# Broadcast of the C rows over partitions in the Mamba block: operand format, selector, buffers and semaphores reworked

A Trainium2 kernel in raw Bass, reviewed for correctness before it was run.

## The reference

~~~python
import numpy as np
import jax
import jax.numpy as jnp
def _softmax(x, axis=-1):
    return jax.nn.softmax(x, axis=axis)
def _gelu(x):
    return jax.nn.gelu(x, approximate=True)
def _silu(x):
    return jax.nn.silu(x)
def _sigmoid(x):
    return jax.nn.sigmoid(x)
def _layernorm(x, axis=-1, eps=1e-05):
    m = jnp.mean(x, axis=axis, keepdims=True)
    v = jnp.var(x, axis=axis, keepdims=True)
    return (x - m) / jnp.sqrt(v + eps)
def _scatter_add(tgt, idx, src, axis=0):
    return tgt.at[idx].add(src)
def _segment_sum(src, seg, n):
    return jax.ops.segment_sum(src, seg, n)
kernel_name = 'mk_seq_postln_d1_jaxref_r8_ec8872'
def setup_inputs(seed: int=0):
    np.random.seed(seed)
    _w = jnp.asarray
    def _L0_attn_setup():
        import jax, jax.numpy as jnp
        from jax import lax
        import numpy as np
        D_MODEL, D_INNER, D_STATE, D_CONV, DT_RANK = (256, 512, 16, 4, 128)
        B, L = (2, 128)
        key = jax.random.key(seed)
        ks = jax.random.split(key, 10)
        s = 0.02
        x = jax.random.normal(ks[0], (B, L, D_MODEL), jnp.float32)
        W_in = jax.random.normal(ks[1], (2 * D_INNER, D_MODEL), jnp.float32) * s
        conv_w = jax.random.normal(ks[2], (D_INNER, D_CONV), jnp.float32) * s
        conv_b = jax.random.normal(ks[3], (D_INNER,), jnp.float32) * s
        W_x = jax.random.normal(ks[4], (DT_RANK + 2 * D_STATE, D_INNER), jnp.float32) * s
        W_dt = jax.random.normal(ks[5], (D_INNER, DT_RANK), jnp.float32) * s
        b_dt = jax.random.normal(ks[6], (D_INNER,), jnp.float32) * s
        A_log = jnp.log(jnp.broadcast_to(jnp.arange(1, D_STATE + 1, dtype=jnp.float32), (D_INNER, D_STATE)))
        Dp = jnp.ones((D_INNER,), jnp.float32)
        W_out = jax.random.normal(ks[7], (D_MODEL, D_INNER), jnp.float32) * s
        return {'x': x, 'W_in': W_in, 'conv_w': conv_w, 'conv_b': conv_b, 'W_x': W_x, 'W_dt': W_dt, 'b_dt': b_dt, 'A_log': A_log, 'Dp': Dp, 'W_out': W_out}
    _L0_attn_in = _L0_attn_setup()
    def _L0_ffn_setup():
        import jax, jax.numpy as jnp
        import numpy as np
        H = 256
        NH = 16
        NOPE = 128
        ROPE = 64
        VD = 128
        QHD = NOPE + ROPE
        E = 16
        I = 176
        TOPK = 4
        NSH = 2
        SHI = I * NSH
        EPS = 1e-06
        B, S = (2, 128)
        def rmsnorm(x, w):
            return x * jax.lax.rsqrt(jnp.mean(x * x, axis=-1, keepdims=True) + EPS) * w
        key = jax.random.key(seed)
        ks = jax.random.split(key, 12)
        sd = lambda fan_in: 1.0 / np.sqrt(fan_in)
        return {'hidden_states': jax.random.normal(ks[0], (B, S, H), jnp.float32), 'positions': jnp.broadcast_to(jnp.arange(S, dtype=jnp.int32), (B, S)), 'ln1_w': jnp.ones((H,), jnp.float32), 'ln2_w': jnp.ones((H,), jnp.float32), 'q_w': jax.random.normal(ks[1], (NH * QHD, H), jnp.float32) * sd(H), 'kv_w': jax.random.normal(ks[2], (NH * (NOPE + VD) + ROPE, H), jnp.float32) * sd(H), 'o_w': jax.random.normal(ks[3], (H, NH * VD), jnp.float32) * sd(NH * VD), 'gate_w': jax.random.normal(ks[4], (E, H), jnp.float32) * sd(H), 'w1': jax.random.normal(ks[5], (E, 2 * I, H), jnp.float32) * sd(H), 'w2': jax.random.normal(ks[6], (E, H, I), jnp.float32) * sd(I), 'sh_gu_w': jax.random.normal(ks[7], (2 * SHI, H), jnp.float32) * sd(H), 'sh_down_w': jax.random.normal(ks[8], (H, SHI), jnp.float32) * sd(SHI)}
    _L0_ffn_in = _L0_ffn_setup()
    _d = {'L0_attn_x': _L0_attn_in['x'], 'L0_attn_W_in': _L0_attn_in['W_in'], 'L0_attn_conv_w': _L0_attn_in['conv_w'], 'L0_attn_conv_b': _L0_attn_in['conv_b'], 'L0_attn_W_x': _L0_attn_in['W_x'], 'L0_attn_W_dt': _L0_attn_in['W_dt'], 'L0_attn_b_dt': _L0_attn_in['b_dt'], 'L0_attn_A_log': _L0_attn_in['A_log'], 'L0_attn_Dp': _L0_attn_in['Dp'], 'L0_attn_W_out': _L0_attn_in['W_out'], 'L0_ffn_positions': _L0_ffn_in['positions'], 'L0_ffn_ln1_w': _L0_ffn_in['ln1_w'], 'L0_ffn_ln2_w': _L0_ffn_in['ln2_w'], 'L0_ffn_q_w': _L0_ffn_in['q_w'], 'L0_ffn_kv_w': _L0_ffn_in['kv_w'], 'L0_ffn_o_w': _L0_ffn_in['o_w'], 'L0_ffn_gate_w': _L0_ffn_in['gate_w'], 'L0_ffn_w1': _L0_ffn_in['w1'], 'L0_ffn_w2': _L0_ffn_in['w2'], 'L0_ffn_sh_gu_w': _L0_ffn_in['sh_gu_w'], 'L0_ffn_sh_down_w': _L0_ffn_in['sh_down_w']}
    _x0 = _d['L0_attn_x']
    _d['L0_attn_x'] = jax.random.normal(jax.random.fold_in(jax.random.key(seed), 1), (4, 256, 256), dtype=_x0.dtype)
    del _x0
    return _d
def reference(L0_attn_x, L0_attn_W_in, L0_attn_conv_w, L0_attn_conv_b, L0_attn_W_x, L0_attn_W_dt, L0_attn_b_dt, L0_attn_A_log, L0_attn_Dp, L0_attn_W_out, L0_ffn_positions, L0_ffn_ln1_w, L0_ffn_ln2_w, L0_ffn_q_w, L0_ffn_kv_w, L0_ffn_o_w, L0_ffn_gate_w, L0_ffn_w1, L0_ffn_w2, L0_ffn_sh_gu_w, L0_ffn_sh_down_w):
    def _L0_attn_ref(x, W_in, conv_w, conv_b, W_x, W_dt, b_dt, A_log, Dp, W_out):
        import jax, jax.numpy as jnp
        from jax import lax
        import numpy as np
        D_MODEL, D_INNER, D_STATE, D_CONV, DT_RANK = (256, 512, 16, 4, 128)
        B, L = (2, 128)
        b, l, _ = x.shape
        d_inner, d_state = A_log.shape
        dt_rank = W_dt.shape[1]
        d_conv = conv_w.shape[1]
        xz = jnp.einsum('bld,ed->ble', x, W_in)
        xp, z = jnp.split(xz, 2, axis=-1)
        xpad = jnp.pad(xp, ((0, 0), (d_conv - 1, 0), (0, 0)))
        xc = conv_b + sum((xpad[:, k:k + l, :] * conv_w[:, k] for k in range(d_conv)))
        xc = jax.nn.silu(xc)
        dbc = jnp.einsum('ble,fe->blf', xc, W_x)
        dt = dbc[..., :dt_rank]
        Bm = dbc[..., dt_rank:dt_rank + d_state]
        Cm = dbc[..., dt_rank + d_state:]
        delta = jax.nn.softplus(jnp.einsum('blr,er->ble', dt, W_dt) + b_dt)
        A = -jnp.exp(A_log)
        dA = jnp.exp(delta[..., None] * A)
        dBx = delta[..., None] * Bm[:, :, None, :] * xc[..., None]
        def step(h, inp):
            dA_t, dBx_t = inp
            h = dA_t * h + dBx_t
            return (h, h)
        h0 = jnp.zeros((b, d_inner, d_state), x.dtype)
        _, hs = lax.scan(step, h0, (jnp.swapaxes(dA, 0, 1), jnp.swapaxes(dBx, 0, 1)))
        hs = jnp.swapaxes(hs, 0, 1)
        y = jnp.einsum('bles,bls->ble', hs, Cm) + xc * Dp
        y = y * jax.nn.silu(z)
        return jnp.einsum('ble,de->bld', y, W_out)
    def _L0_ffn_ref(hidden_states, positions, ln1_w, ln2_w, q_w, kv_w, o_w, gate_w, w1, w2, sh_gu_w, sh_down_w):
        import jax, jax.numpy as jnp
        import numpy as np
        H = 256
        NH = 16
        NOPE = 128
        ROPE = 64
        VD = 128
        QHD = NOPE + ROPE
        E = 16
        I = 176
        TOPK = 4
        NSH = 2
        SHI = I * NSH
        EPS = 1e-06
        B, S = (2, 128)
        def rmsnorm(x, w):
            return x * jax.lax.rsqrt(jnp.mean(x * x, axis=-1, keepdims=True) + EPS) * w
        b, s, h = hidden_states.shape
        x = rmsnorm(hidden_states, ln1_w)
        q = jnp.einsum('bsh,dh->bsd', x, q_w).reshape(b, s, NH, QHD)[..., :NOPE]
        kv = jnp.einsum('bsh,dh->bsd', x, kv_w)
        k = kv[..., :NH * NOPE].reshape(b, s, NH, NOPE)
        v = kv[..., NH * NOPE:NH * (NOPE + VD)].reshape(b, s, NH, VD)
        scale = QHD ** (-0.5)
        scores = jnp.einsum('bqnd,bknd->bnqk', q, k) * scale
        causal = jnp.tril(jnp.ones((s, s), bool))
        scores = jnp.where(causal, scores, -1000000000.0)
        p = jax.nn.softmax(scores, axis=-1)
        attn = jnp.einsum('bnqk,bknd->bqnd', p, v).reshape(b, s, NH * VD)
        attn_out = jnp.einsum('bsd,hd->bsh', attn, o_w)
        hid = hidden_states + attn_out
        x2 = rmsnorm(hid, ln2_w).reshape(-1, h)
        logits = x2 @ gate_w.T
        probs = jax.nn.softmax(logits, axis=-1)
        top_w, top_i = jax.lax.top_k(probs, TOPK)
        top_w = top_w / jnp.sum(top_w, axis=-1, keepdims=True)
        wfull = jnp.sum(jax.nn.one_hot(top_i, E, dtype=x2.dtype) * top_w[..., None], axis=1)
        gu = jnp.einsum('th,eih->tei', x2, w1)
        g, u = (gu[..., :I], gu[..., I:])
        act = jax.nn.silu(g) * u
        down = jnp.einsum('tei,ehi->teh', act, w2)
        routed = jnp.einsum('te,teh->th', wfull, down)
        sgu = x2 @ sh_gu_w.T
        sg, su = (sgu[..., :SHI], sgu[..., SHI:])
        shared = jax.nn.silu(sg) * su @ sh_down_w.T
        return hid + (routed + shared).reshape(b, s, h)
    x = L0_attn_x
    x = _layernorm(x + _L0_attn_ref(x, L0_attn_W_in, L0_attn_conv_w, L0_attn_conv_b, L0_attn_W_x, L0_attn_W_dt, L0_attn_b_dt, L0_attn_A_log, L0_attn_Dp, L0_attn_W_out), axis=-1)
    x = _layernorm(x + _L0_ffn_ref(x, L0_ffn_positions, L0_ffn_ln1_w, L0_ffn_ln2_w, L0_ffn_q_w, L0_ffn_kv_w, L0_ffn_o_w, L0_ffn_gate_w, L0_ffn_w1, L0_ffn_w2, L0_ffn_sh_gu_w, L0_ffn_sh_down_w), axis=-1)
    return x
_drawn_inputs = setup_inputs
def setup_inputs(seed=0):
    import zlib
    import numpy as np
    out = dict(_drawn_inputs(seed))
    spreads = {'L0_attn_Dp': (1.0, 0.6), 'L0_ffn_ln1_w': (1.0, 0.2), 'L0_ffn_ln2_w': (1.0, 0.2)}
    factors = {'L0_attn_W_in': 8.0,
     'L0_attn_conv_w': 8.0,
     'L0_attn_conv_b': 8.0,
     'L0_attn_W_x': 8.0,
     'L0_attn_W_dt': 8.0,
     'L0_attn_b_dt': 8.0,
     'L0_attn_A_log': 8.0,
     'L0_attn_W_out': 8.0}
    for name, (base, spread) in spreads.items():
        noise = np.random.default_rng([zlib.crc32(name.encode()), seed]).standard_normal(out[name].shape)
        drawn = base * np.exp(spread * noise) if base else spread * noise
        out[name] = jnp.asarray(drawn.astype(out[name].dtype))
    for name, factor in factors.items():
        out[name] = (out[name] * factor).astype(out[name].dtype)
    return out
~~~

## The kernel before

This version passed the check below.

Parts that the change does not touch are left out, as marked.

~~~python
from contextlib import ExitStack
import numpy as np
import concourse.bass as bass
from concourse import mybir
F32 = mybir.dt.float32
F32R = mybir.dt.float32r
BF16 = mybir.dt.bfloat16
ALU = mybir.AluOpType
ACT = mybir.ActivationFunctionType
AX = mybir.AxisListType
P = 128
BATCH, SEQ, D = 4, 256, 256
T = BATCH * SEQ
TT = T // P
DC = D // P
HALF = T // 2
E_IN = 512
EC = E_IN // P
NS = 16
NTAP = 4
DT_RANK = 128
CH = NTAP + 3 + NS
NH, HD, ROPE = 16, 128, 64
QSCALE = float(HD + ROPE) ** -0.5
GH = 4
NG = NH // GH
PACK = 1024
NE, EI, TOPK, NSH = 16, 176, 4, 2
SHI = NSH * EI
SH_TILES = (SHI + P - 1) // P
NM_R = NE * EI // P
NM = SH_TILES + NM_R
GM = 5
NMG = NM // GM
FPACK = 3 * D
LN_EPS, RMS_EPS = 1e-5, 1e-6
MASKED = -1.0e30
def banks(ps, first, n=1):
    return ps[:, first:first + n, :].rearrange("p b n -> p (b n)")
PHASES = 4
RING = 8
UNITS = PHASES * NS
UNIT = 2 * HALF
B_BUFS = C_BUFS = 3
SHARED = (2 * GH * PACK + EC * BATCH * (SEQ + NTAP - 1) + 4 * EC * T + NS * P // 2 + (B_BUFS + C_BUFS) * HALF
          + RING * UNIT)
TURN_AT = (4, 6, 18, 20, 22, 24)
OUT_AT = (36, 44, 52, 56)
PACK_AFTER = (42, 44, 46, 50)
STATS_BEHIND, VARIANCES_AFTER, ROOTS_AFTER, NEWTON_AFTER = 7, 52, 54, 55
SCALE_AFTER = (58, 58, 60, 60)
class Space:
    def __init__(self, nc, keep):
        with ExitStack() as ctx:
            def sb(name, shape, dt=F32):
                return ctx.enter_context(nc.sbuf_tensor(f"m_{name}", shape, dt))
            self.first = sb("first", [P, 2, GH * PACK])
            self.xpad = sb("xpad", [P, EC, BATCH, SEQ + NTAP - 1])
            self.conv, self.xc, self.delta, self.du = (sb(n, [P, EC, T]) for n in ("conv", "xc", "delta", "du"))
            self.sel = sb("sel", [P, NS, P], BF16)
            self.c_sb = sb("c_sb", [P, C_BUFS, HALF])
            self.b_sb = sb("b_sb", [P, B_BUFS, HALF])
            self.ring = sb("ring", [P, RING, UNIT])
        with ExitStack() as ctx:
            def parts(name, shape):
                return [ctx.enter_context(nc.sbuf_tensor(f"a_{name}{part}", shape, F32R)) for part in "hl"]
            def sb(name, shape):
                return ctx.enter_context(nc.sbuf_tensor(f"a_{name}", shape, F32))
            self.w = parts("w", [P, GH, PACK])
            ol = ctx.enter_context(nc.sbuf_tensor("a_ol", [P, GH, T], F32R))
            sb("gap0", [P, EC * BATCH * (NTAP - 1)])
            self.o = ctx.enter_context(nc.sbuf_tensor("a_oh", [P, GH, T], F32R)), ol
# ... lines 73 to 78 left out
        with ExitStack() as ctx:
            def sb(name, shape, dt=F32):
                return ctx.enter_context(nc.sbuf_tensor(f"e_{name}", shape, dt))
# ... lines 82 to 96 left out
class Rows:
    BANK = ((0, 4), (5, 0))
    def __init__(self, nc, ctx, keep, ps, space):
        def sem(n):
            return ctx.enter_context(nc.semaphore(f"rows_{n}"))
# ... lines 102 to 113 left out
    def high(self, act, half, c):
        act.wait_ge(self.turned, 2 * half + c + 1)
        self.nc.scalar.activation(self.hi[:, c, half * HALF:(half + 1) * HALF], self.ps[:, self.BANK[half][c], :],
                                  ACT.Copy, scale=self.keep["ln1"][:, c:c + 1]).then_inc(self.hi_done, 1)
    def low(self, dve, half, c):
        toks = slice(half * HALF, (half + 1) * HALF)
        dve.wait_ge(self.hi_done, 2 * half + c + 1)
        self.nc.vector.scalar_tensor_tensor(out=self.lo[:, c, toks], in0=self.ps[:, self.BANK[half][c], :],
                                            scalar=self.keep["ln1"][:, c:c + 1], in1=self.hi[:, c, toks].bitcast(F32),
                                            op0=ALU.mult, op1=ALU.subtract).then_inc(self.lo_done, 1)
def mamba_block(nc, ctx, d, keep, ps, space, rows):
    def sb(name, shape, dt=F32):
        return ctx.enter_context(nc.sbuf_tensor(name, shape, dt))
    def sem(name):
        return ctx.enter_context(nc.semaphore(name))
    x1, hid, ident, stats = keep["x1"], keep["hid"], keep["ident"], keep["stats"]
    wh, wl = space.first[:, 0, :], space.first[:, 1, :]
    xT = wh[:, 0:DC * T].rearrange("p (c t) -> p c t", c=DC)
    w_in = wh[:, DC * T:DC * (T + 2 * E_IN)].rearrange("p (c e) -> p c e", c=DC)
    w_x = wl[:, 0:EC * 2 * P].rearrange("p (c n) -> p c n", c=EC)
    dt = wl[:, EC * 2 * P:EC * 2 * P + T]
    w_dt = wl[:, EC * 2 * P + T:EC * 2 * P + T + E_IN]
    w_out = space.fifth.rearrange("p (c n) -> p c n", c=EC)
    chan = sb("m_chan", [P, EC, CH])
    negA = sb("m_negA", [P, EC, NS])
    xpad, conv, xc, delta, du = space.xpad, space.conv, space.xc, space.delta, space.du
    z = xpad[:].rearrange("p c b t -> p c (b t)")[:, :, 0:T]
    bcp = space.rest[:, 0:T // 2].bitcast(BF16)
    dp_diag = space.rest[:, T // 2:T // 2 + EC * P].rearrange("p (c n) -> p c n", c=EC)
    b_T = space.rest[:, T // 2 + EC * P:T // 2 + EC * P + TT * NS].rearrange("p (i s) -> p i s", i=TT)
    sel, b_sb, c_sb = space.sel, space.b_sb, space.c_sb
    bc_rows = wl[0:2 * NS, 0:T]
    ring = space.ring
    DA_BANK, IN_BANK, Y_BANK, TURN_BANK, C_BANK = 4, 6, 2, 0, 1
    def decay_of(n):
        if n % 2 == 0:
            return banks(ps, DA_BANK, 2)
        k = n // 2 % 2
        if n < UNITS // 2:
            return wh[:, k * UNIT:(k + 1) * UNIT]
        return wl[:, (2 + k) * UNIT:(3 + k) * UNIT]
    def du_T(half, i):
        at = (2 - 2 * half) * UNIT + i * E_IN
        return wl[:, at:at + E_IN]
    def bank_of(k):
        return Y_BANK if k == 1 else TURN_BANK
    PROD_MOVES = UNITS // 2 + 4
    def prod_of(n, i):
        k = n // 2 % 2
        if n < PROD_MOVES:
            at = (2 + k) * UNIT + i * 2 * P
            return wh[:, at:at + 2 * P]
        return delta[:, 2 * k + i // 2, i % 2 * 2 * P:(i % 2 + 1) * 2 * P]
    spa, spl, spu, spt = (ring[:, 2 * i:2 * i + 2, :] for i in range(4))
    bcr = du[:, 0, :]
    yT = conv
    ld_chan, ld_x0, ld_x1, ld_w0, ld_w1, ld_w2, ld_wx, ld_wdt, ld_wo = (
        sem(f"m_ld_{n}") for n in ("chan", "x0", "x1", "w0", "w1", "w2", "wx", "wdt", "wo"))
    pads_ready = sem("m_pads_ready")
    sel_zero, sel_ready = sem("m_sel_zero"), sem("m_sel_ready")
    pair_ready, pair_free = sem("m_pair_ready"), sem("m_pair_free")
    conv_step = sem("m_conv_step")
    xc_ready = sem("m_xc_ready")
    dt_ready, dt_sb_ready = sem("m_dt_ready"), sem("m_dt_sb_ready")
    bc_ready, bc_part, bc_rest = sem("m_bc_ready"), sem("m_bc_part"), sem("m_bc_rest")
    abs_ready, e_ready = sem("m_abs_ready"), sem("m_e_ready")
    u_ready, l_ready, t_ready = sem("m_u_ready"), sem("m_l_ready"), sem("m_t_ready")
    rt_ready, delta_ready, du_ready = sem("m_rt_ready"), sem("m_delta_ready"), sem("m_du_ready")
    a_exp, a_ready = sem("m_a_exp"), sem("m_a_ready")
    dp_ready = sem("m_dp_ready")
    ld_xt = sem("m_ld_xt")
    rows_ready, rows_stored = sem("m_rows_ready"), sem("m_rows_stored")
# ... lines 186 to 204 left out
    def pair_banks(r):
        return banks(ps, 2 * (r % 2 if r < DELTA0 else r % 4), 2)
    def phase(n):
        return n // NS
    def by_vector(n):
# ... lines 210 to 212 left out
    def pool_below(n):
        return n - vector_below(n)
    def halves(ph):
        half = ph // 2
        return slice(half * HALF, (half + 1) * HALF)
# ... lines 218 to 223 left out
    LATE_BANK = {4: 0, 5: 5, 6: 6, 7: 7}
    N_OUT = len(OUT_AT)
# ... lines 226 to 230 left out
    bc_dram = nc.dram_tensor("bc", (2 * NS, T), F32, kind="Internal").ap()
    conv_b, b_dt, d_p = ([chan[:, c, NTAP + k:NTAP + k + 1] for c in range(EC)] for k in range(3))
    def sync(sp):
# ... lines 234 to 246 left out
        def load_b(n):
            k = n // 2
            if k >= B_BUFS:
                sp.wait_ge(dbx_ready, k - B_BUFS + 1)
            sp.dma_start(b_sb[:, k % B_BUFS, :], bc_dram[n % NS:n % NS + 1, halves(phase(n))].to_broadcast([P, HALF])
                         ).then_inc(ld_b[k % B_BUFS], 16)
        def load_c(n):
            k = pool_below(n)
            if k >= C_BUFS:
                sp.wait_ge(hcp_ready, k - C_BUFS + 1)
            row = NS + n % NS
            sp.dma_start(c_sb[:, k % C_BUFS, :], bc_dram[row:row + 1, halves(phase(n))].to_broadcast([P, HALF])
                         ).then_inc(ld_c[k % C_BUFS], 16)
        sp.wait_ge(rows_ready, 1)
        sp.dma_start(bc_dram, bc_rows).then_inc(rows_stored, 16)
        sp.wait_ge(rows_stored, 16)
        load_b(0)
        load_b(2)
        load_c(0)
        for n in range(0, UNITS, 2):
            if n + 4 < UNITS:
                load_b(n + 4)
            for m in (n + 1, n + 2):
                if m < UNITS and not by_vector(m):
                    load_c(m)
    def gpsimd(pool):
        nc.gpsimd.memset(xpad[:, :, :, 0:NTAP - 1], 0.0).then_inc(pads_ready, 1)
        nc.gpsimd.memset(sel[:], 0.0).then_inc(sel_zero, 1)
        pool.wait_ge(sel_zero, 1)
        for n, q in enumerate((0, 2, 3)):
            if n:
                pool.wait_ge(sel_ready, n)
            v = sel[32 * q:32 * q + 32, :, :]
            nc.gpsimd.affine_select(out=v, in_=v, compare_op=ALU.not_equal, fill=1.0, base=-NS,
                                    pattern=[[-1, NS], [0, P]], channel_multiplier=1
                                    ).then_inc(sel_ready, 1)
        pool.wait_ge(sel_ready, 3)
        mask, identb = keep["mask"], keep["identb"]
        nc.gpsimd.memset(identb[:], 0.0).then_inc(att_zero, 1)
        nc.gpsimd.memset(mask[:], 0.0).then_inc(att_zero, 1)
        pool.wait_ge(att_zero, 2)
        nc.gpsimd.affine_select(out=identb[:], in_=identb[:], compare_op=ALU.not_equal, fill=1.0, base=0,
                                pattern=[[-1, P]], channel_multiplier=1).then_inc(att_shaped, 1)
        for at in (0, 2 * P):
            nc.gpsimd.affine_select(out=mask[:, at:at + P], in_=mask[:, at:at + P], compare_op=ALU.is_ge,
                                    fill=MASKED, base=0, pattern=[[-1, P]], channel_multiplier=1
                                    ).then_inc(att_shaped, 1)
        pool.wait_ge(att_shaped, 3)
        def unit_in(n):
            ph, k = phase(n), n // 2
            pool.wait_ge(ld_b[k % B_BUFS], 16 * (k // B_BUFS + 1))
            if n == 2:
                pool.wait_ge(dbx_ready, 1)
            if n >= RING:
                pool.wait_ge(summed, 2 * (n - RING + 1))
            nc.gpsimd.tensor_tensor(
                split(slot(n)), du[:, pair_of(ph):pair_of(ph) + 2, halves(ph)],
                b_sb[:, k % B_BUFS:k % B_BUFS + 1, :].to_broadcast([P, 2, HALF]), ALU.mult).then_inc(dbx_ready, 1)
        def times_c(n):
            k = pool_below(n)
            pool.wait_ge(ld_c[k % C_BUFS], 16 * (k // C_BUFS + 1))
            pool.wait_ge(scan_done, n + 1)
            nc.gpsimd.tensor_tensor(
# ... lines 310 to 318 left out
        for j in range(GH):
# ... lines 320 to 324 left out
            nc.gpsimd.tensor_tensor(space.w[1][:, j, :], keep["raw"][:, j, :], space.w[0][:, j, :].bitcast(F32),
                                    ALU.subtract).then_inc(w_done, 1)
        for half in range(2):
            pool.wait_ge(turned, 2 * half + 2)
            pool.wait_ge(newton, 4 * half + 4)
            for i in range(half * TT // 2, (half + 1) * TT // 2):
                nc.gpsimd.tensor_scalar(x1[:, i, :], hid[:, i, :], stats[:, i, 0:1], norm[:, 1, 0, i:i + 1],
                                        ALU.subtract, ALU.mult).then_inc(kept, 1)
        pool.wait_ge(kept, TT)
        nc.gpsimd.tensor_copy(hid[:], x1[:]).then_inc(hid_ready, 1)
    def tensor(pe):
        def pair(r, steps):
            if r >= Z0:
                pe.wait_ge(pair_free, r - 3)
            elif r == DELTA0 + 3:
                pe.wait_ge(bc_rest, 1)
                pe.wait_ge(rows_ready, 1)
            elif 2 <= r < DELTA0 + 2:
                pe.wait_ge(pair_free, r - 1)
            for th in range(2):
                if r == 0 and th == 1:
                    pe.wait_ge(ld_x1, 16)
                for k, (lhs, rhs) in enumerate(steps):
                    mm = nc.tensor.matmul(pair_banks(r)[:, th * HALF:(th + 1) * HALF], lhs,
                                          rhs[:, th * HALF:(th + 1) * HALF], start=(k == 0), stop=(k == len(steps) - 1))
            mm.then_inc(pair_ready, 1)
        def project_in(r, c):
            pair(r, [(w_in[:, k, c * P:(c + 1) * P], xT[:, k, :]) for k in range(DC)])
        def broadcast_c(n):
            if n > 1:
                pe.wait_ge(hc_ready, vector_below(n))
            nc.tensor.matmul(ps[:, C_BANK, :], sel[:, n % NS, :], bcp[:, halves(phase(n))],
                             start=True, stop=True).then_inc(c_ready, 1)
        def turn_b():
            for i in range(TT):
                mm = nc.tensor.transpose(ps[:, TURN_BANK, i * NS:(i + 1) * NS], bc_rows[0:NS, i * P:(i + 1) * P],
                                         ident[0:NS, 0:NS])
            mm.then_inc(turn_ready, 1)
        def turn_du(k):
            half, c = k // EC, k % EC
            if k == 1:
                pe.wait_ge(pair_free, Z0 + 2)
            else:
                pe.wait_ge(turn_free, k + 1)
# ... lines 369 to 384 left out
        def project_x(c):
            pe.wait_ge(xc_ready, c + 1)
            for o in range(2):
# ... lines 388 to 390 left out
                if c == EC - 1:
                    mm.then_inc(dt_ready if o == 0 else bc_ready, 1)
        pe.wait_ge(ld_w0, 16)
        pe.wait_ge(ld_x0, 16)
# ... lines 395 to 398 left out
        pe.wait_ge(ld_wx, 16)
        for c in range(EC):
            project_x(c)
        pe.wait_ge(ld_wdt, 16)
        pe.wait_ge(dt_sb_ready, 1)
        for c in range(EC):
            pair(DELTA0 + c, [(w_dt[:, c * P:(c + 1) * P], dt)])
        pe.wait_ge(ld_w2, 16)
        for c in range(EC):
            project_in(Z0 + c, EC + c)
        pe.wait_ge(pair_free, Z0 + 1)
        turn_b()
        pe.wait_ge(bc_part, 3)
        pe.wait_ge(sel_ready, 3)
        broadcast_c(1)
        for k in range(2):
            turn_du(k)
        def start_y(ph):
            if ph == 0:
                pe.wait_ge(dp_ready, EC)
                pe.wait_ge(turn_free, 3)
            for c in range(2):
                if ph:
                    pe.wait_ge(y_done, 2 * ph - 1 + c)
                nc.tensor.matmul(ps[:, Y_BANK + c, :], dp_diag[:, pair_of(ph) + c, :], xc[:, pair_of(ph) + c, halves(ph)],
                                 start=True, stop=False, skip_group_check=True)
# ... lines 425 to 493 left out
    def scalar(act):
        act.wait_ge(ld_chan, 16)
        nc.scalar.activation(negA[:], chan[:, :, NTAP + 3:], ACT.Exp).then_inc(a_exp, 1)
        nc.scalar.preload_act_table_set("silu_and_others")
        act.wait_ge(pads_ready, 1)
        def copy_xp(c):
# ... lines 500 to 502 left out
            nc.scalar.activation(conv[:, c, :], banks(ps, 2 * (c % 2), 2), ACT.Identity, bias=conv_b[c],
                                 scale=taps(c, NTAP - 1)).then_inc(pair_free, 1)
        def silu_xc(c):
            act.wait_ge(conv_step, (NTAP - 1) * (c + 1))
            nc.scalar.activation(xc[:, c, :], conv[:, c, :], ACT.Silu).then_inc(xc_ready, 1)
        def take_z(c):
# ... lines 509 to 518 left out
        act.wait_ge(dt_ready, 1)
        nc.scalar.activation(dt, banks(ps, 4, 2), ACT.Copy).then_inc(dt_sb_ready, 1)
        def relu_v(c):
            nc.scalar.activation(conv[:, c, :], pair_banks(DELTA0 + c), ACT.Relu, bias=b_dt[c]
# ... lines 523 to 550 left out
                                 ).then_inc(turn_free, 1)
        def product(n):
            ph = phase(n)
            if n >= 4:
                act.wait_ge(in_ready, n // 2 - 1)
            if n % NS == 1:
                act.wait_ge(turn_free, 1 + EC * (ph // 2) + pair_of(ph) + 2)
            for i in range(TT // 2):
                tile = ph // 2 * (TT // 2) + i
                mm = nc.scalar.activation(prod_of(n, i), du_T(ph // 2, i)[:, pair_of(ph) * P:(pair_of(ph) + 2) * P],
                                          ACT.Copy, scale=b_T[:, tile, n % NS:n % NS + 1])
            mm.then_inc(prod_ready, 1)
        def cast_bc(k):
            act.wait_ge(bc_ready if k == 0 else bc_rest, max(k, 1))
            rows, src = slice(P // 2 if k == 1 else 3 * P // 4 if k else 0, P), banks(ps, 6, 2) if k == 0 else bcr
            nc.scalar.activation(bcp[rows, :], src[rows, :], ACT.Copy).then_inc(bc_part, 1)
        cast_bc(0)
        abs_v(0)
        relu_v(0)
        exp_v(0)
        abs_v(1)
        cast_bc(1)
        log_u(0)
        relu_v(1)
        exp_v(1)
        cast_bc(2)
        abs_v(2)
        log_u(1)
        relu_v(2)
        exp_v(2)
        abs_v(3)
        log_u(2)
        relu_v(3)
        exp_v(3)
        log_u(3)
        nc.scalar.preload_act_table_set("silu_and_others")
        take_z(0)
        take_z(1)
# ... lines 589 to 610 left out
        def take_out(k):
            act.wait_ge(o_ready, k + 1)
            nc.scalar.activation(hid[:, 2 * k:2 * k + 2, :].rearrange("p i n -> p (i n)"), ps[:, TURN_BANK, :],
                                 ACT.Copy).then_inc(o_free, 1)
        def pack(j):
            act.wait_ge(keep["ld_attn"][j], 16)
            nc.scalar.activation(space.w[0][:, j, :], keep["raw"][:, j, :], ACT.Copy).then_inc(wh_done, 1)
        def roots(half):
            of = norm[:, :, :, tiles_of(half)]
# ... lines 620 to 627 left out
        def keep_row(i):
            act.wait_ge(st, i + 1)
            nc.scalar.activation(hid[:, i, :], ps[:, LATE_BANK[i], 0:D], ACT.Copy).then_inc(x_kept, 1)
        act.wait_ge(a_ready, 1)
        act.wait_ge(dA_zeroed, 2)
# ... lines 633 to 648 left out
                if n == SCALE_AFTER[i]:
                    scale_row(i)
        act.wait_ge(keep["ld_ln1"], 16)
        act.wait_ge(dbx_ready, UNITS // 2)
        rows.high(act, 0, 0)
        rows.high(act, 0, 1)
        for i in range(TT // 2, TT):
            keep_row(i)
        roots(1)
    def vector(dve):
        dve.wait_ge(a_exp, 1)
        nc.vector.tensor_scalar(negA[:], negA[:], -1.0, None, ALU.mult).then_inc(a_ready, 1)
        for c in range(EC):
            dve.wait_ge(pair_free, c + 1)
            out = conv[:, c, :].rearrange("p (b t) -> p b t", b=BATCH)
            for k in range(NTAP - 1):
                if k:
                    dve.wait_ge(conv_step, (NTAP - 1) * c + k)
                nc.vector.scalar_tensor_tensor(out=out, in0=xpad[:, c, :, k:k + SEQ], scalar=taps(c, k), in1=out,
                                               op0=ALU.mult, op1=ALU.add).then_inc(conv_step, 1)
        for c in range(EC):
            nc.vector.tensor_scalar(dp_diag[:, c, :], ident[:], d_p[c], None, ALU.mult).then_inc(dp_ready, 1)
        def rest_bc(k):
            dve.wait_ge(bc_part, k)
            rows, src = slice(k * P // 4 + P // 4, P), banks(ps, 6, 2) if k == 1 else bcr
            nc.vector.tensor_tensor(bcr[rows, :], src[rows, :], bcp[rows, :], ALU.subtract).then_inc(bc_rest, 1)
        def one_plus(c):
            dve.wait_ge(e_ready, c + 1)
            if c >= 2:
                dve.wait_ge(t_ready, c - 1)
            nc.vector.tensor_scalar(spu[:, c % 2, :], spa[:, c % 2, :], 1.0, None, ALU.add).then_inc(u_ready, 1)
            dve.wait_ge(u_ready, c + 1)
            if c >= 2:
                dve.wait_ge(rt_ready, c - 1)
            nc.vector.scalar_tensor_tensor(out=spt[:, c % 2, :], in0=spu[:, c % 2, :], scalar=-1.0,
                                           in1=spa[:, c % 2, :], op0=ALU.add, op1=ALU.subtract).then_inc(t_ready, 1)
        def relu_rest(c):
            dve.wait_ge(pair_free, DELTA0 + c + 1)
            dve.wait_ge(t_ready, c + 1)
            nc.vector.tensor_tensor(conv[:, c, :], conv[:, c, :], spt[:, c % 2, :], ALU.subtract).then_inc(rt_ready, 1)
        def sum_delta(c):
            dve.wait_ge(l_ready, c + 1)
            dve.wait_ge(rt_ready, c + 1)
            nc.vector.tensor_tensor(delta[:, c, :], conv[:, c, :], spl[:, c % 2, :], ALU.add).then_inc(delta_ready, 1)
        def times_x(c):
            if c == 0:
                dve.wait_ge(bc_part, 3)
            dve.wait_ge(delta_ready, c + 1)
            nc.vector.tensor_tensor(du[:, c, :], delta[:, c, :], xc[:, c, :], ALU.mult).then_inc(du_ready, 1)
        rest_bc(1)
        nc.vector.tensor_copy(bc_rows, banks(ps, 6, 2)[0:2 * NS, :]).then_inc(rows_ready, 1)
        one_plus(0)
        relu_rest(0)
        rest_bc(2)
        one_plus(1)
        sum_delta(0)
        relu_rest(1)
        one_plus(2)
        sum_delta(1)
        relu_rest(2)
        times_x(0)
        one_plus(3)
        sum_delta(2)
        relu_rest(3)
        times_x(1)
        times_x(2)
# ... lines 715 to 741 left out
        def finish_y(ph):
            for c in range(2):
                dve.wait_ge(summed, 2 * (ph + 1) * NS - 1 + c)
                nc.vector.tensor_tensor(yT[:, pair_of(ph) + c, halves(ph)], z[:, pair_of(ph) + c, halves(ph)],
                                        ps[:, Y_BANK + c, :], ALU.mult).then_inc(y_done, 1)
# ... lines 747 to 802 left out
        for i in range(TT // 2, TT):
            nc.vector.tensor_scalar(x1[:, i, :], hid[:, i, :], stats[:, i, 0:1], norm[:, 1, 1, i:i + 1],
                                    ALU.subtract, ALU.mult).then_inc(xr_ready, 1)
    return sync, gpsimd, tensor, scalar, vector
def layernorm(nc, dve, src, dst, keep, ready, st, ag, sq, rc, nw, ln, parts):
    bn, stats = keep["bn"], keep["stats"]
    for part, (first, stop) in enumerate(parts):
        for i in range(first, stop):
            ready(i)
            nc.vector.bn_stats(bn[:, i, :], src[:, i, :]).then_inc(st, 1)
            if i > first:
                dve.wait_ge(st, i)
# ... lines 815 to 819 left out
        for i in range(first, stop):
            nc.vector.tensor_scalar(dst[:, i, :], src[:, i, :], stats[:, i, 0:1], stats[:, i, 3:4],
                                    ALU.subtract, ALU.mult).then_inc(ln, 1)
def inverse_root(nc, dve, stats, col, eps, scale, rc, nw, before=0):
    r0, n0 = 2 * before, 4 * before
# ... lines 825 to 842 left out
def attention_block(nc, ctx, d, keep, ps, space, rows):
    def sb(name, shape, dt=F32):
        return ctx.enter_context(nc.sbuf_tensor(name, shape, dt))
    def sem(name):
        return ctx.enter_context(nc.semaphore(f"a_{name}"))
# ... lines 848 to 859 left out
    FIRST_UNITS = ((0, 1), (2, 4), (4, 6), (5, 7), (1, 0), (3, 1), (6, 0), (7, 1))
    FIRST = len(FIRST_UNITS)
    PER_GROUP = 6 * GH + TT
    OUT_COLS = slice(768, PACK)
    LAST = NG - 1
    LAST_BANK = (0, 0, 1, 1, 0, 4, 1, 5)
# ... lines 866 to 891 left out
    def late_output(pe, i):
        if LAST_BANK[i] < 2:
            pe.wait_ge(r_free, out_unit(LAST, 2 * LAST_BANK[i] + 1) + 1)
        last_output(i, range(GH - 1))
        pe.wait_ge(ol_done, (LAST + 1) * (GH * BATCH))
        last_output(i, [GH - 1]).then_inc(r_ready, 1)
    def last_sum(dve, i):
# ... lines 899 to 902 left out
    def sync(sp):
# ... lines 904 to 910 left out
        for j in range(GM):
            if j < GH:
                sp.wait_ge(w_done, NG * GH + j + 1)
            sp.dma_start(raw[:, j, 0:FPACK], d["expert_w"][j]).then_inc(keep["ld_expert"][j], 16)
    def gpsimd(pool):
        def pack(k, j, cols):
            pool.wait_ge(wh_done, k + 1)
            nc.gpsimd.tensor_tensor(w[1][:, j, cols], raw[:, j, cols], w[0][:, j, cols].bitcast(F32),
                                    ALU.subtract).then_inc(w_done, 1)
        with pool.Fori(1, NG) as g:
            for j in range(GH):
                pack(g * GH + j, j, slice(0, PACK))
        for j in range(GH):
            pack(NG * GH + j, j, OUT_COLS)
    def tensor(pe):
        def project(n, u, j_next, pair_next, tile0):
            pe.wait_ge(r_free, n - 1)
# ... lines 928 to 969 left out
        def outputs(g):
            pe.wait_ge(ol_done, g * (GH * BATCH) + GH * BATCH)
            pe.wait_ge(w_done, g * GH + 2 * GH)
            for i in range(TT):
# ... lines 974 to 978 left out
        def early_output(i):
            if i == 0:
                pe.wait_ge(r_free, out_unit(LAST, 0))
                pe.wait_ge(ol_done, LAST * (GH * BATCH) + (GH - 1) * BATCH)
                pe.wait_ge(w_done, LAST * GH + 2 * GH - 1)
            last_output(i, range(GH - 1))
        def last_pair(i):
            pe.wait_ge(ol_done, LAST * (GH * BATCH) + (GH - 1) * BATCH + i // 2 + 1)
            if i == 0:
                pe.wait_ge(w_done, LAST * GH + 2 * GH)
# ... lines 989 to 1069 left out
    def high_of_o(act, n, j, b):
        act.wait_ge(o_ready, n + 1)
        nc.scalar.activation(o[0][:, j, b * SEQ:(b + 1) * SEQ], ps[:, 6 + b % 2, 0:SEQ],
                             ACT.Copy).then_inc(oh_done, 1)
    def scalar(act):
        def high_o(n, j, b):
            high_of_o(act, n, j, b)
        def pack(j, loads, cols=slice(0, PACK)):
            act.wait_ge(ld_w[j], loads)
            nc.scalar.activation(w[0][:, j, cols], raw[:, j, cols], ACT.Copy).then_inc(wh_done, 1)
        def high_of(n, u, bank, out):
            act.wait_ge(r_ready, n + 1)
            nc.scalar.activation(out, bank, ACT.Copy, scale=QSCALE if u < 2 else 1.0).then_inc(rh_done, 1)
        def high(n, u, out):
            high_of(n, u, ring(u), out)
# ... lines 1085 to 1090 left out
        def high_p(n, b):
            act.wait_ge(pT_ready, n + 1)
            if not (isinstance(n, int) and n < 2):
                act.wait_ge(o_ready, n - 1)
            nc.scalar.activation(pT[0][:, b % 2, :], ps[:, 4 + b % 2, 0:3 * P], ACT.Copy).then_inc(ph_done, 1)
        def first(s):
            u, bank = FIRST_UNITS[s]
# ... lines 1098 to 1151 left out
    def vector(dve):
# ... lines 1153 to 1162 left out
        def maxes(n, b):
            dve.wait_ge(s_ready, n + 1)
            if not (isinstance(n, int) and n < BATCH):
                dve.wait_ge(pT_ready, n + (1 - BATCH))
            nc.vector.memset(rs[:, b, :], 0.0)
            for t, cols in ((0, slice(0, P)), (1, slice(P, 3 * P))):
# ... lines 1169 to 1179 left out
        def low_p(n, b):
            dve.wait_ge(ph_done, n + 1)
            nc.vector.tensor_tensor(pT[1][:, b % 2, :], ps[:, 4 + b % 2, 0:3 * P], pT[0][:, b % 2, :].bitcast(F32),
                                    ALU.subtract).then_inc(pl_done, 1)
        def low_o(n, j, b):
            toks = slice(b * SEQ, (b + 1) * SEQ)
            dve.wait_ge(oh_done, n + 1)
            nc.vector.tensor_tensor(o[1][:, j, toks], ps[:, 6 + b % 2, 0:SEQ], o[0][:, j, toks].bitcast(F32),
                                    ALU.subtract).then_inc(ol_done, 1)
        def add_output(g):
            if isinstance(g, int) and g == 0:
# ... lines 1191 to 1266 left out
    def scores_over(engine):
        engine.wait_ge(s_ready, NH * BATCH)
    return (sync, gpsimd, tensor, scalar, vector), (late_output, last_high, last_sum, summed, scores_over)
def expert_block(nc, ctx, d, keep, ps, space, xn, after, out):
    def sb(name, shape, dt=F32):
        return ctx.enter_context(nc.sbuf_tensor(name, shape, dt))
    def sem(name):
        return ctx.enter_context(nc.semaphore(f"e_{name}"))
# ... lines 1275 to 1282 left out
    wt_dram = nc.dram_tensor("wt", (NE, T), F32, kind="Internal").ap()
# ... lines 1284 to 1301 left out
    N_SH = 2 * SH_TILES
    LN_PARTS = ((0, 4), (4, 6), (6, 8))
    def tiles_of(half):
        return slice(half * TT // 2, (half + 1) * TT // 2)
    def halves(half):
        return slice(half * HALF, (half + 1) * HALF)
    def turn_bank(half, c):
        return ps[:, 2 + 2 * half + c, :]
    FIRST_TILES = ((0, 0), (1, 0), (0, 1), (1, 1))
    DOWN_AT = [[k] for k in range(GM - 2)] + [[GM - 2, GM - 1], []]
    def sync(sp):
# ... lines 1313 to 1342 left out
        sp.wait_ge(stored, 16 * TT)
    def gpsimd(pool):
        pool.wait_ge(gh_done, 1)
        nc.gpsimd.tensor_tensor(gate[1][:], gate_raw[:], gate[0][:].bitcast(F32), ALU.subtract).then_inc(gl_done, 1)
        def rest(j, k, cols, high, low):
            pool.wait_ge(high, j + 1)
            nc.gpsimd.tensor_tensor(w[1][:, k, cols], raw[:, k, cols], w[0][:, k, cols].bitcast(F32),
                                    ALU.subtract).then_inc(low, 1)
        for k in range(2):
            rest(k, k, slice(0, 2 * D), wh_done, w_done)
        pool.wait_ge(scaled, TT)
        for i in range(TT):
            nc.gpsimd.tensor_tensor(hid[:, i, :], hid[:, i, :], x1[:, i, :], ALU.add).then_inc(x_added, 1)
        for k in range(2, GM):
            rest(k, k, slice(0, 2 * D), wh_done, w_done)
        with pool.Fori(0, NMG) as g:
            for k in range(GM):
                for kd in DOWN_AT[k]:
                    rest(g * GM + kd, kd, slice(2 * D, 3 * D), dh_done, d_done)
                rest(g * GM + (k + GM), k, slice(0, 2 * D), wh_done, w_done)
    def tensor(pe):
        def turn(half):
            for c in range(DC):
# ... lines 1366 to 1448 left out
    def scalar(act):
        act.wait_ge(keep["ld_small"], 32)
        nc.scalar.activation(gate[0][:], gate_raw[:], ACT.Copy).then_inc(gh_done, 1)
        def high_w(k, loads):
            act.wait_ge(ld_w[k], loads)
            nc.scalar.activation(w[0][:, k, 0:2 * D], raw[:, k, 0:2 * D], ACT.Copy).then_inc(wh_done, 1)
        def high_d(g, k):
            act.wait_ge(ld_w[k], g * 16 + 32)
            if k == 0 and not (isinstance(g, int) and g == 0):
                act.wait_ge(dn_ready, g * TT)
            nc.scalar.activation(w[0][:, k, 2 * D:3 * D], raw[:, k, 2 * D:3 * D], ACT.Copy).then_inc(dh_done, 1)
        def squares(i):
            summed(act, i)
# ... lines 1462 to 1489 left out
        def take_logits(half):
            act.wait_ge(lgT_ready, half + 1)
            nc.scalar.activation(wT[:, halves(half)], ps[0:NE, 6 + half, :], ACT.Copy).then_inc(lgT_done, 1)
        def silu(n, slot):
            act.wait_ge(g_ready, n + 1)
# ... lines 1495 to 1497 left out
        def high(n, slot, k, th):
            act.wait_ge(aw_done, n + 1)
            nc.scalar.activation(a[0][:, k, th * HALF:(th + 1) * HALF], aw[:, slot, :], ACT.Copy).then_inc(ah_done, 1)
        def first_tiles():
            take_logits(0)
# ... lines 1503 to 1546 left out
    def vector(dve):
# ... lines 1548 to 1571 left out
        def low_x(half, c):
            dve.wait_ge(hi_done, 2 * half + c + 1)
            nc.vector.scalar_tensor_tensor(out=xn[1][:, c, halves(half)], in0=turn_bank(half, c),
                                           scalar=ln_w[:, c:c + 1], in1=xn[0][:, c, halves(half)].bitcast(F32),
                                           op0=ALU.mult, op1=ALU.subtract).then_inc(xn_done, 1)
        fourth = top[:, :, TOPK - 1:TOPK].to_broadcast([P, TT, NE])
        def top_logits():
# ... lines 1579 to 1596 left out
        def routing_weights():
# ... lines 1598 to 1600 left out
            chain(nc.vector.reciprocal(tot[:], tot[:]))
            nc.vector.tensor_tensor(wf[:], ex[:], tot[:].to_broadcast([P, TT, NE]), ALU.mult).then_inc(wf_done, 1)
        def products(g, n, slot, k, th):
            dve.wait_ge(u_ready, n + 1)
# ... lines 1605 to 1685 left out
def constants(nc, ctx):
    def sb(name, shape, dt=F32):
        return ctx.enter_context(nc.sbuf_tensor(name, shape, dt))
# ... lines 1689 to 1704 left out
    for name in ("ld_small", "wh_done", "w_done", "hid_ready", "x_kept"):
        keep[name] = ctx.enter_context(nc.semaphore(name))
    keep["ld_expert"] = [ctx.enter_context(nc.semaphore(f"ld_expert{j}")) for j in range(GM)]
    keep["ld_attn"] = [ctx.enter_context(nc.semaphore(f"ld_attn{j}")) for j in range(GH)]
    keep["ld_ln1"] = ctx.enter_context(nc.semaphore("ld_ln1"))
    made, shaped = ctx.enter_context(nc.semaphore("c_made")), ctx.enter_context(nc.semaphore("c_shaped"))
# ... lines 1711 to 1721 left out
def program(nc, d, out):
    with ExitStack() as ctx:
        ps = ctx.enter_context(nc.psum_tensor("ps", [P, 8, 512], F32))
        keep = constants(nc, ctx)
        with ExitStack() as part:
            space = Space(nc, keep)
            part.enter_context(nc.sbuf_tensor("shared", [P, SHARED], F32))
# ... lines 1729 to 1804 left out
def kernel(**inputs):
# ... lines 1806 to 1809 left out
    d = {k: nc.dram_tensor(f"in_{k}", v.shape, mybir.dt.from_np(v.dtype), kind="ExternalInput").ap()
         for k, v in arrays.items()}
    out = nc.dram_tensor("out", (P, TT, D), F32, kind="ExternalOutput").ap()
# ... lines 1813 to 1817 left out
~~~

## The change

The PE broadcast of one C row to all 128 partitions used a three-way bf16 split of the B/C rows and a [P, NS, P] bf16 selector. The change uses a two-way float32r split instead: ScalarE writes the high part and VectorE overwrites the upper 64 partitions in place with the remainder. The selector shrinks to [P, NS], and each column is stretched to a 128-wide stationary operand by a zero-step access pattern. This removes two ScalarE casts, one VectorE subtraction, the scratch `bcr` and several waits.

~~~diff
--- before.py
+++ after.py
@@ -41,9 +41,9 @@
 RING = 8
 UNITS = PHASES * NS
 UNIT = 2 * HALF
 B_BUFS = C_BUFS = 3
-SHARED = (2 * GH * PACK + EC * BATCH * (SEQ + NTAP - 1) + 4 * EC * T + NS * P // 2 + (B_BUFS + C_BUFS) * HALF
+SHARED = (2 * GH * PACK + EC * BATCH * (SEQ + NTAP - 1) + 4 * EC * T + T + (B_BUFS + C_BUFS) * HALF
           + RING * UNIT)
 TURN_AT = (4, 6, 18, 20, 22, 24)
 OUT_AT = (36, 44, 52, 56)
 PACK_AFTER = (42, 44, 46, 50)
@@ -56,9 +56,9 @@
                 return ctx.enter_context(nc.sbuf_tensor(f"m_{name}", shape, dt))
             self.first = sb("first", [P, 2, GH * PACK])
             self.xpad = sb("xpad", [P, EC, BATCH, SEQ + NTAP - 1])
             self.conv, self.xc, self.delta, self.du = (sb(n, [P, EC, T]) for n in ("conv", "xc", "delta", "du"))
-            self.sel = sb("sel", [P, NS, P], BF16)
+            self.bcp = sb("bcp", [P, T], F32R)
             self.c_sb = sb("c_sb", [P, C_BUFS, HALF])
             self.b_sb = sb("b_sb", [P, B_BUFS, HALF])
             self.ring = sb("ring", [P, RING, UNIT])
         with ExitStack() as ctx:
@@ -137,12 +137,13 @@
     chan = sb("m_chan", [P, EC, CH])
     negA = sb("m_negA", [P, EC, NS])
     xpad, conv, xc, delta, du = space.xpad, space.conv, space.xc, space.delta, space.du
     z = xpad[:].rearrange("p c b t -> p c (b t)")[:, :, 0:T]
-    bcp = space.rest[:, 0:T // 2].bitcast(BF16)
+    bcp = space.bcp
+    pick, sel = sb("m_pick", [P, NS]), sb("m_sel", [P, NS], F32R)
     dp_diag = space.rest[:, T // 2:T // 2 + EC * P].rearrange("p (c n) -> p c n", c=EC)
     b_T = space.rest[:, T // 2 + EC * P:T // 2 + EC * P + TT * NS].rearrange("p (i s) -> p i s", i=TT)
-    sel, b_sb, c_sb = space.sel, space.b_sb, space.c_sb
+    b_sb, c_sb = space.b_sb, space.c_sb
     bc_rows = wl[0:2 * NS, 0:T]
     ring = space.ring
     DA_BANK, IN_BANK, Y_BANK, TURN_BANK, C_BANK = 4, 6, 2, 0, 1
     def decay_of(n):
@@ -164,14 +165,13 @@
             at = (2 + k) * UNIT + i * 2 * P
             return wh[:, at:at + 2 * P]
         return delta[:, 2 * k + i // 2, i % 2 * 2 * P:(i % 2 + 1) * 2 * P]
     spa, spl, spu, spt = (ring[:, 2 * i:2 * i + 2, :] for i in range(4))
-    bcr = du[:, 0, :]
     yT = conv
     ld_chan, ld_x0, ld_x1, ld_w0, ld_w1, ld_w2, ld_wx, ld_wdt, ld_wo = (
         sem(f"m_ld_{n}") for n in ("chan", "x0", "x1", "w0", "w1", "w2", "wx", "wdt", "wo"))
     pads_ready = sem("m_pads_ready")
-    sel_zero, sel_ready = sem("m_sel_zero"), sem("m_sel_ready")
+    sel_zero, pick_ready, sel_ready = sem("m_sel_zero"), sem("m_pick_ready"), sem("m_sel_ready")
     pair_ready, pair_free = sem("m_pair_ready"), sem("m_pair_free")
     conv_step = sem("m_conv_step")
     xc_ready = sem("m_xc_ready")
     dt_ready, dt_sb_ready = sem("m_dt_ready"), sem("m_dt_sb_ready")
@@ -270,18 +270,17 @@
                 if m < UNITS and not by_vector(m):
                     load_c(m)
     def gpsimd(pool):
         nc.gpsimd.memset(xpad[:, :, :, 0:NTAP - 1], 0.0).then_inc(pads_ready, 1)
-        nc.gpsimd.memset(sel[:], 0.0).then_inc(sel_zero, 1)
+        nc.gpsimd.memset(pick[:], 0.0).then_inc(sel_zero, 1)
         pool.wait_ge(sel_zero, 1)
-        for n, q in enumerate((0, 2, 3)):
+        for n, q in enumerate((0, 2)):
             if n:
-                pool.wait_ge(sel_ready, n)
-            v = sel[32 * q:32 * q + 32, :, :]
+                pool.wait_ge(pick_ready, n)
+            v = pick[32 * q:32 * q + 32, :]
             nc.gpsimd.affine_select(out=v, in_=v, compare_op=ALU.not_equal, fill=1.0, base=-NS,
-                                    pattern=[[-1, NS], [0, P]], channel_multiplier=1
-                                    ).then_inc(sel_ready, 1)
-        pool.wait_ge(sel_ready, 3)
+                                    pattern=[[-1, NS]], channel_multiplier=1).then_inc(pick_ready, 1)
+        pool.wait_ge(pick_ready, 2)
         mask, identb = keep["mask"], keep["identb"]
         nc.gpsimd.memset(identb[:], 0.0).then_inc(att_zero, 1)
         nc.gpsimd.memset(mask[:], 0.0).then_inc(att_zero, 1)
         pool.wait_ge(att_zero, 2)
@@ -352,9 +351,9 @@
             pair(r, [(w_in[:, k, c * P:(c + 1) * P], xT[:, k, :]) for k in range(DC)])
         def broadcast_c(n):
             if n > 1:
                 pe.wait_ge(hc_ready, vector_below(n))
-            nc.tensor.matmul(ps[:, C_BANK, :], sel[:, n % NS, :], bcp[:, halves(phase(n))],
+            nc.tensor.matmul(ps[:, C_BANK, :], sel[:, n % NS:n % NS + 1].to_broadcast([P, P]), bcp[:, halves(phase(n))],
                              start=True, stop=True).then_inc(c_ready, 1)
         def turn_b():
             for i in range(TT):
                 mm = nc.tensor.transpose(ps[:, TURN_BANK, i * NS:(i + 1) * NS], bc_rows[0:NS, i * P:(i + 1) * P],
@@ -407,10 +406,10 @@
         for c in range(EC):
             project_in(Z0 + c, EC + c)
         pe.wait_ge(pair_free, Z0 + 1)
         turn_b()
-        pe.wait_ge(bc_part, 3)
-        pe.wait_ge(sel_ready, 3)
+        pe.wait_ge(bc_rest, 1)
+        pe.wait_ge(sel_ready, 1)
         broadcast_c(1)
         for k in range(2):
             turn_du(k)
         def start_y(ph):
@@ -559,22 +558,17 @@
                 tile = ph // 2 * (TT // 2) + i
                 mm = nc.scalar.activation(prod_of(n, i), du_T(ph // 2, i)[:, pair_of(ph) * P:(pair_of(ph) + 2) * P],
                                           ACT.Copy, scale=b_T[:, tile, n % NS:n % NS + 1])
             mm.then_inc(prod_ready, 1)
-        def cast_bc(k):
-            act.wait_ge(bc_ready if k == 0 else bc_rest, max(k, 1))
-            rows, src = slice(P // 2 if k == 1 else 3 * P // 4 if k else 0, P), banks(ps, 6, 2) if k == 0 else bcr
-            nc.scalar.activation(bcp[rows, :], src[rows, :], ACT.Copy).then_inc(bc_part, 1)
-        cast_bc(0)
+        act.wait_ge(bc_ready, 1)
+        nc.scalar.activation(bcp[:], banks(ps, 6, 2), ACT.Copy).then_inc(bc_part, 1)
         abs_v(0)
         relu_v(0)
         exp_v(0)
         abs_v(1)
-        cast_bc(1)
         log_u(0)
         relu_v(1)
         exp_v(1)
-        cast_bc(2)
         abs_v(2)
         log_u(1)
         relu_v(2)
         exp_v(2)
@@ -657,8 +651,10 @@
         roots(1)
     def vector(dve):
         dve.wait_ge(a_exp, 1)
         nc.vector.tensor_scalar(negA[:], negA[:], -1.0, None, ALU.mult).then_inc(a_ready, 1)
+        dve.wait_ge(pick_ready, 2)
+        nc.vector.tensor_copy(sel[:], pick[:]).then_inc(sel_ready, 1)
         for c in range(EC):
             dve.wait_ge(pair_free, c + 1)
             out = conv[:, c, :].rearrange("p (b t) -> p b t", b=BATCH)
             for k in range(NTAP - 1):
@@ -667,12 +663,12 @@
                 nc.vector.scalar_tensor_tensor(out=out, in0=xpad[:, c, :, k:k + SEQ], scalar=taps(c, k), in1=out,
                                                op0=ALU.mult, op1=ALU.add).then_inc(conv_step, 1)
         for c in range(EC):
             nc.vector.tensor_scalar(dp_diag[:, c, :], ident[:], d_p[c], None, ALU.mult).then_inc(dp_ready, 1)
-        def rest_bc(k):
-            dve.wait_ge(bc_part, k)
-            rows, src = slice(k * P // 4 + P // 4, P), banks(ps, 6, 2) if k == 1 else bcr
-            nc.vector.tensor_tensor(bcr[rows, :], src[rows, :], bcp[rows, :], ALU.subtract).then_inc(bc_rest, 1)
+        def rest_bc():
+            dve.wait_ge(bc_part, 1)
+            nc.vector.tensor_tensor(bcp[P // 2:P, :], banks(ps, 6, 2)[P // 2:P, :], bcp[P // 2:P, :].bitcast(F32),
+                                    ALU.subtract).then_inc(bc_rest, 1)
         def one_plus(c):
             dve.wait_ge(e_ready, c + 1)
             if c >= 2:
                 dve.wait_ge(t_ready, c - 1)
@@ -690,17 +686,14 @@
             dve.wait_ge(l_ready, c + 1)
             dve.wait_ge(rt_ready, c + 1)
             nc.vector.tensor_tensor(delta[:, c, :], conv[:, c, :], spl[:, c % 2, :], ALU.add).then_inc(delta_ready, 1)
         def times_x(c):
-            if c == 0:
-                dve.wait_ge(bc_part, 3)
             dve.wait_ge(delta_ready, c + 1)
             nc.vector.tensor_tensor(du[:, c, :], delta[:, c, :], xc[:, c, :], ALU.mult).then_inc(du_ready, 1)
-        rest_bc(1)
+        rest_bc()
         nc.vector.tensor_copy(bc_rows, banks(ps, 6, 2)[0:2 * NS, :]).then_inc(rows_ready, 1)
         one_plus(0)
         relu_rest(0)
-        rest_bc(2)
         one_plus(1)
         sum_delta(0)
         relu_rest(1)
         one_plus(2)
~~~

## The check

The check is the build for the chip, then a run in the instruction-level simulator with its race detector on. The run must end, and the outputs must be finite and agree with the reference within bounds. The ways it can end:

A. it passes
B. a data race: two accesses to the same memory (SBUF, PSUM or DRAM) that nothing orders, a PSUM bank conflict among them
C. a semaphore race: a wait that different increments can meet, or an increment or clear that is not ordered with a wait and can change what the wait sees
D. deadlock or hang: instructions wait on each other for ever, whether the build finds the cycle, the simulator stops, or the run times out
E. NaN or inf turns up in an output or on the way
F. wrong values: finite, but they differ from the reference by more than the check allows
G. a read of memory that was never written or still holds another tile's data, or an access out of bounds
H. the build refuses the kernel: no space, an operand or instruction that the hardware rules do not allow, or a check of the builder such as low-precision accumulation
I. the chip stops the program with an error

## The review, before the run

**Space and aliasing.** `sel` held 16·128 bf16 values, 4096 bytes per partition. `bcp` holds 1024 float32r values, also 4096 bytes. `SHARED` changes from `NS * P // 2` to `T`, and both are 1024, so every later offset (`c_sb`, `b_sb`, `ring`) stays put and the `a_` and `e_` overlays still line up. The old `sel` was written from the start of the kernel and read by PE until the last `broadcast_c`. The new `bcp` is written later and last read by the same matmul. `rows.high` waits for `dbx_ready` at `UNITS // 2`, which fits an overlay on `du`, not on `bcp`. `pick` and `sel` add 64 bytes each per partition. The full budget is not visible, but the addition is small.

**Selector.** `pick` is zeroed over all 128 partitions. Two selects then put 1.0 at rows 16+n and 80+n of column n. The waits are `sel_zero` 1, `pick_ready` 1 and `pick_ready` 2, against one and two increments. VectorE waits for `pick_ready` 2 before `tensor_copy(sel[:], pick[:])`. GpSimd needs no other engine before that point, so the early wait cannot close a cycle. The copy gives the float32r operand a producer that writes float32r. Rows 96–127 and 32–63 stay zero, and `bcp` is finite there.

**`bcp`.**
- ScalarE waits for `bc_ready` 1, writes all 128 rows and raises `bc_part` to 1.
- VectorE waits for `bc_part` 1, reads PSUM rows 64–127 and the same `bcp` rows, writes those rows in place, and raises `bc_rest` to 1.
- PE waits for `bc_rest` 1 and `sel_ready` 1 before `broadcast_c(1)`. The ScalarE write of rows 0–63 is ordered through VectorE.
- The in-place subtraction has identical input and output addresses, and its PSUM and SBUF inputs both start at partition 64.

**PSUM banks 6–7.** `pair(DELTA0 + 3)` still waits for `bc_rest` 1 and `rows_ready` 1. These cover the VectorE reads directly and the ScalarE read through `bc_part`. `C_BANK` 1 is guarded by the existing `pair_free` wait at `Z0 + 1`, then by `hc_ready`.

**Dropped waits.** `bc_part` now ends at 1 and `bc_rest` at 1. Every visible wait asks for at most 1, and the old `bc_part` 3 waits on PE and in `times_x` are gone. `times_x(0)` needed its wait only because `bcr` was `du[:, 0, :]`, which is no longer scratch. `cast_bc(2)` also made ScalarE wait for `one_plus(0)` indirectly, before `abs_v(2)` rewrites `spa[:, 0, :]`. The body of `abs_v` is not shown. However, `abs_v(3)` needs `one_plus(1)`, which `bc_rest` 2 never covered, so a `t_ready` wait for c ≥ 2 must already exist. `log_u(2)` likewise needs `sum_delta(0)`, which came after `rest_bc(2)`. On VectorE, the `e_ready` wait in `one_plus(1)` replaces the lost `bc_part` 2.

**Numerics.** The output is 1·hi(row 16+n) + 1·lo(row 80+n). The PSUM rows are the same duplicates that the old selector read at quadrants 0 and 2. High plus remainder in float32r is the scheme the attention and expert weights already use, so losing the third part should not matter.

**Operand rules.** Both matmul operands are float32r with K = 128, M = 128 and N = 512, and the fp32 output fills one bank. The least trusted place is `sel[:, n % NS:n % NS + 1].to_broadcast([P, P])`, a zero-step stationary operand in float32r. Partitions still come from dim 0 and the later dim is an ordinary element step. The Trainium skill's TensorE page allows column steps from −1023 to 1024 for the fast weight path, which includes 0. Nothing shown forbids it.

Chances: A 77%, B 6%, C 1%, D 3%, E 1%, F 4%, G 1%, H 6%, I 1%.

Forecast: A.

## The result

The version passed the check. It also gave the right result on a Trainium2 chip.

## An earlier try

An earlier version of this change failed with a data race:

~~~text
RaceCondition: Serialization hazard (Pool instruction with Q7 core 0 writing SBUF partitions 64-79 then Pool instruction with Q7 core 4 writing SBUF partitions 64-79): the earlier instruction is Pool instruction #13 and engine Pool is only synchronized with Pool instructions through #12 when the current instruction issues; two Q7 cores both reading, or both writing, the same 16 SBUF partitions at the same time can corrupt data and hang the Pool engine (seen on trn2 hardware). Make the Pool engine wait for the earlier instruction's completion before it issues the current one.
Earlier instruction:
I-427 :  PL TensorScalarAffineSelect out=[dt.float32@m_pick_set+1024:[[16, 32], [1, 16]]] in=[R[Pool_val_1065353216_428], dt.float32@m_pick_set+1024:[[16, 32], [1, 16]]] base=-16 pattern=[[-1, 16]] channel_multiplier=1 compare_op=AluOpType.not_equal fill_value=nan  update:S[m_pick_ready]++1
Current instruction:
I-430 :  PL Memset out=[dt.bfloat16@identb_set:[[128, 128], [1, 128]]] mode=Const constant=0  update:S[m_att_zero]++1
~~~

From that version to this one:

~~~diff
--- before.py
+++ after.py
@@ -273,18 +273,19 @@
         nc.gpsimd.memset(xpad[:, :, :, 0:NTAP - 1], 0.0).then_inc(pads_ready, 1)
         nc.gpsimd.memset(pick[:], 0.0).then_inc(sel_zero, 1)
         pool.wait_ge(sel_zero, 1)
         for n, q in enumerate((0, 2)):
             if n:
                 pool.wait_ge(pick_ready, n)
             v = pick[32 * q:32 * q + 32, :]
             nc.gpsimd.affine_select(out=v, in_=v, compare_op=ALU.not_equal, fill=1.0, base=-NS,
                                     pattern=[[-1, NS]], channel_multiplier=1).then_inc(pick_ready, 1)
+        pool.wait_ge(pick_ready, 2)
         mask, identb = keep["mask"], keep["identb"]
         nc.gpsimd.memset(identb[:], 0.0).then_inc(att_zero, 1)
         nc.gpsimd.memset(mask[:], 0.0).then_inc(att_zero, 1)
         pool.wait_ge(att_zero, 2)
         nc.gpsimd.affine_select(out=identb[:], in_=identb[:], compare_op=ALU.not_equal, fill=1.0, base=0,
                                 pattern=[[-1, P]], channel_multiplier=1).then_inc(att_shaped, 1)
         for at in (0, 2 * P):
             nc.gpsimd.affine_select(out=mask[:, at:at + P], in_=mask[:, at:at + P], compare_op=ALU.is_ge,
                                     fill=MASKED, base=0, pattern=[[-1, P]], channel_multiplier=1
~~~

## Which parts matter

Each of these was run through the same check:

- the change without its part at lines 274 to 356 (from `nc.gpsimd.memset(sel[:], 0.0).then_inc(sel_zero, 1)`) of the kernel before: was refused by the build ("AssertionError: memset: ap has dtype dt.float32r, which MEMSET cannot write (the compiler back end fails NEFF generation with NCC_IXCG864, an ISA check); memset a float32 bitcast of the access pattern instead, ap.bitcast(dt.float32), which fills it with the constant's float32 bits (a float32r matmul truncates the low 12 mantissa bits of whatever the tile holds) /   line 1807, in kernel: program(nc, d, out) /   line 1733, in program: @block.gpsimd")

## Why

The least obvious place is the GpSimd hand-over from `pick` to `identb`, and the earlier try decides it. That try lacked the line `pool.wait_ge(pick_ready, 2)` before `nc.gpsimd.memset(identb[:], 0.0)` and failed with a serialization hazard on Pool.

The two instructions share no bytes. The printed select starts at element 1024 of `m_pick_set`, which is partition 64 at 16 elements per partition, so it is the second select (q = 2). The tool says Q7 core 0 writes partitions 64-79 for it, while core 4 writes those partitions for the 128-partition memset. Pool was synchronized only through the instruction before. The wait makes Pool hold until that select completes. The old code had `pool.wait_ge(sel_ready, 3)` at the same point.

The run with one part left out explains the staging tile. With the old text from the memset through the broadcast, the build refused to memset a float32r tile. In this version `pick` is F32, GpSimd fills it, and `nc.vector.tensor_copy(sel[:], pick[:]).then_inc(sel_ready, 1)` makes the float32r operand. The message offers a float32 bitcast as another way; that was not run.

The chain on `bcp` goes through one engine at a time:
- ScalarE writes all rows and raises `bc_part` to 1.
- VectorE does `dve.wait_ge(bc_part, 1)`, subtracts in place on rows 64–127, and raises `bc_rest` to 1.
- PE does `pe.wait_ge(bc_rest, 1)` and `pe.wait_ge(sel_ready, 1)` before `broadcast_c(1)`.

PE also waits for `bc_rest` 1 earlier in its program, in `pair(DELTA0 + 3)`, so its read of rows 64–127 is ordered behind the VectorE write even before the wait at `broadcast_c(1)`; a wait for `bc_part` 1 alone would not give that order (not run). Had the old wait for `bc_part` 3 stayed on PE or in `times_x`, it could never be met, because only one increment remains (not run).

The in-place subtraction has the same input and output rows, with one input in PSUM and one in SBUF. The Trainium skill's VectorE page gives `tensor_tensor` no mode that splits one tensor over both ports, so the write does not run ahead into unread elements.

In the PSUM pair that `banks(ps, 6, 2)` names, ScalarE reads first and VectorE follows through `bc_part`. `pair(DELTA0 + 3)` still waits for `bc_rest` 1 and `rows_ready` 1. The constant `DELTA0` lies in lines left out.

The shared space is unchanged; `pick` and the new `sel` add 64 bytes each per partition outside it. The old `sel` took 16·128 bf16 values, or 4096 bytes, and the new `bcp` takes 1024 four-byte values, also 4096 bytes. `SHARED` swaps `NS * P // 2` = 1024 for `T` = 1024.

`times_x(0)` could lose its wait because `du[:, 0, :]` is no longer scratch. Deleting `cast_bc(2)` also removed an indirect wait of ScalarE on `one_plus(0)`. The bodies of `abs_v` and `log_u` are left out, so that this is covered rests on the race-free run, not on a line shown.

For the numbers, the tool message says a float32r matmul truncates the low 12 mantissa bits. The selector adds row 16+n, the high part, and row 80+n, the remainder, each multiplied by 1. The result agreed with the reference. How the float32r write rounds, how much margin is left, and whether the high part alone would have passed are not settled.

## On a chip

This version also gave the right result on a Trainium2 chip, so the zero-step float32r stationary operand and the in-place subtraction worked there in that run. That one run does not show that every ordering holds under other timing. The Pool hazard rests on the tool message, which says it was seen on trn2 hardware, and the earlier try's behaviour on a chip was not run.

## The review in hindsight

The forecast was right. What decided it was following `bcp` from ScalarE through VectorE to PE with each semaphore's final value ("`bc_part` now ends at 1 and `bc_rest` at 1. Every visible wait asks for at most 1"), together with the 4096-byte match that keeps the overlays in place. The inference about the lost `bc_rest` 2 wait was borne out by the race-free run; the bodies of `abs_v` and `log_u`, on which it rests, are not shown.

There is one real gap. The review lists "`sel_zero` 1, `pick_ready` 1 and `pick_ready` 2, against one and two increments" purely as counts. It does not say why Pool must wait for its own second select before touching `identb`, a different tensor. The earlier try shows that this wait is the line that separates failure from success. The different partition starts, `pick[32 * q:32 * q + 32, :]` followed by a full 128-partition memset, were the sign in the code.

On the operand rule, the review cited a column-step range stated for the fast weight path. The material shown does not say that this path applies to float32r, so that citation was weak support, although the operand did work.

## What to carry to other kernels

When GpSimd instructions change their start partition, check for a wait or an explicit drain between them even if they touch different tensors: two Q7 cores may write the same 16 partitions at the same time. A wait that looks redundant by buffer can be the one that orders them. When an operand becomes float32r, check that the instruction filling it may write that dtype, since MEMSET may not. When a chain of casts is shortened, recount every remaining wait against the new number of increments.
